# A change to a kernel

A Trainium2 kernel in raw Bass. Each change is traced through the code before it is run; then its result is given, and at the end why.

## The inputs

From the reference program:

~~~python
kernel_name = 'mk_decoder_preln_d1_seqx_r4_86ef7a'
~~~

The reference program's inputs, by name, type and shape:

~~~text
x: float32 [16, 128, 1024]
ctx_4096: float32 [16, 128, 1024]
L0_attn_weight_qkv: float32 [6144, 1024]
L0_attn_weight_proj: float32 [1024, 4096]
L0_xattn_Wq: float32 [1024, 1024]
L0_xattn_bq: float32 [1024]
L0_xattn_Wk: float32 [1024, 1024]
L0_xattn_bk: float32 [1024]
L0_xattn_Wv: float32 [1024, 1024]
L0_xattn_bv: float32 [1024]
L0_xattn_interference: float32 [16, 4, 4]
L0_xattn_amp: float32 [1]
L0_xattn_Wo: float32 [1024, 1024]
L0_xattn_bo: float32 [1024]
L0_ffn_U_top: float32 [1024, 64]
L0_ffn_S_top: float32 [64]
L0_ffn_Vh_top: float32 [64, 1024]
L0_ffn_U_tail: float32 [1024, 960]
L0_ffn_S_tail: float32 [960]
L0_ffn_Vh_tail: float32 [960, 1024]
L0_ffn_U_tail_r: float32 [1024, 4]
L0_ffn_S_tail_r: float32 [4]
L0_ffn_Vh_tail_r: float32 [4, 1024]
L0_ffn_alpha: float32 [64]
L0_ffn_beta: float32 [64]
L0_ffn_D: float32 [4]
L0_ffn_R: float32 [4, 4]
L0_ffn_bias: float32 [1024]
~~~

## The kernel

This version passes the check below. Parts that the changes do not touch are left out, as marked.

~~~python
import numpy as np
import concourse.bass as bass
from concourse import mybir
from contextlib import ExitStack
F32 = mybir.dt.float32
F32R = mybir.dt.float32r
ALU = mybir.AluOpType
ACT = mybir.ActivationFunctionType
AX = mybir.AxisListType
P = 128
D = 1024
KC = D // P
HALF = 512
TOKENS = 2048
TILES = 4
BT = TILES * P
BLOCKS = TOKENS // BT
EPS = 1e-5
MASKED = -1e30
SEQ = 16
KVH = 8
QPG = 4
HD = 128
# ... lines 24 to 29 stand in the diff
MS = 4
# ... lines 31 to 38 stand in the diff
        nc.tensor.matmul(out, ah, bl, start=False, stop=False)
        ins = nc.tensor.matmul(out, al, bh, start=False, stop=(last and i == len(parts) - 1))
    return ins
def tile_of(array, index):
    return array[bass.ds(index, 1)].rearrange("a p n -> (a p) n")
class Constants:
    IDENT_READY = 4
    MASKS_READY = 8
    def __init__(self, nc, ctx, sems, ident, causal_t, coef, bias_qkv, eps, b_nat, inter_rows, inter_all, amp_col, s_sb, s_all, alpha, beta):
        def sb(name, shape):
            return ctx.enter_context(nc.sbuf_tensor(f"set_{name}", shape, F32))
        def sem(name):
            return sems.enter_context(nc.semaphore(f"set_{name}"))
        self.nc, self.ident, self.causal_t, self.coef = nc, ident, causal_t, coef
        self.bias_qkv, self.eps = bias_qkv, eps
        self.b_nat, self.inter_rows, self.inter_all, self.amp_col = b_nat, inter_rows, inter_all, amp_col
        self.s_sb, self.s_all, self.alpha, self.beta = s_sb, s_all, alpha, beta
        self.ab = sb("ab", [R_TOP, 2])
        self.mix = sb("mix", [P, CH, P])
        self.same_i = sb("same_i", [P, CH, MS, 2, MS])
        self.inter = sb("inter", [P, CH, MS])
        self.amp = sb("amp", [P, 1])
        self.amp01 = sb("amp01", [P, 1])
        self.same_hd = sb("same_hd", [P, 2 * DK])
        self.same_m = sb("same_m", [P, MS])
        self.mix_rows = sb("mix_rows", [P, CH, MS])
        self.bias_raw = sb("bias_raw", [P, CH, 3])
        self.causal = sb("causal", [P, P])
        self.small_loaded = sem("small_loaded")
        self.masks_built = sem("masks_built")
        self.steps = sem("steps")
        self.bias_mixed = sem("bias_mixed")
    def load(self, sp):
        sp.dma_start(self.inter[:], self.inter_rows).then_inc(self.small_loaded, 16)
        sp.dma_start(self.amp[:], self.amp_col).then_inc(self.small_loaded, 16)
        sp.dma_start(self.bias_raw[:], self.b_nat).then_inc(self.small_loaded, 16)
        sp.dma_start(self.coef[:], self.inter_all).then_inc(self.small_loaded, 16)
        sp.dma_start(self.s_sb[:], self.s_all).then_inc(self.small_loaded, 16)
        sp.dma_start(self.ab[:, 0:1], self.alpha).then_inc(self.small_loaded, 16)
        sp.dma_start(self.ab[:, 1:2], self.beta).then_inc(self.small_loaded, 16)
    def masks(self, pool):
        masks_built, ident, causal, same_hd = self.masks_built, self.ident, self.causal, self.same_hd
# ... lines 81 to 136 left out
    def bias(self, pe, bias_ps):
        pe.wait_ge(self.steps, self.MIX_READY)
        pe.wait_ge(self.small_loaded, 112)
        for c in range(CH):
            ins = self.nc.tensor.matmul(bias_ps[:, c * 3:c * 3 + 3], self.mix[:, c], self.bias_raw[:, c],
                                        start=True, stop=True)
        ins.then_inc(self.bias_mixed, 1)
    def take_bias(self, dve, bias_ps, s_masked):
        dve.wait_ge(self.bias_mixed, 1)
        self.nc.vector.tensor_copy(self.bias_qkv[:].rearrange("p c w -> p (c w)"), bias_ps[:, 0:CH * 3]
# ... lines 147 to 166 stand in the diff
        self.moments_done = sem("moments_done")
        self.std_done = sem("std_done")
        self.rstd_done = sem("rstd_done")
        self.normal = sem("normal")
        self.turned = sem("turned")
        self.hi_done = sem("hi_done")
        self.lo_done = sem("lo_done")
    def moments(self, dve, b, tiles=range(TILES)):
        nc = self.nc
        for t in tiles:
            dve.wait_ge(self.loaded[t], b * 16 + 16)
# ... lines 178 to 186 left out
    def prepare(self, act, function, i):
        self.nc.scalar.activation(self.table[:, i:i + 1], self.eps[:], function)
# ... lines 189 to 201 left out
        t, half = r // 2, r % 2
# ... lines 203 to 208 left out
        t, half = r // 2, r % 2
        return a[:, 4 * half:4 * half + 4, t * P:(t + 1) * P]
    def high(self, act, b, r, bank):
        act.wait_ge(self.turned, b * self.GROUPS + (r + 1))
        self.nc.scalar.activation(self.part(self.xh, r), bank[:].rearrange("p (k n) -> p k n", k=4), ACT.Copy
                                  ).then_inc(self.hi_done, 1)
# ... lines 215 to 219 left out
    def __init__(self, b, g, par, proj=True, attn=True, nxt=True, next_g=None, cross=False, norm=False,
                 steady=True):
        self.b, self.g, self.par = b, g, par
        self.n = b * 8 + g
        self.m = self.n + (-1)
        self.proj, self.attn = proj, attn
        self.nxt = nxt
        self.next_g = g + 1 if next_g is None else next_g
        self.cross = cross
        self.norm = norm
        self.steady = steady
        self.splits = attn and not steady
        self.attn_g = 7 if cross else g + (-1)
        self.attn_b = b + (-1) if cross else b
def unrolled(first_block, step):
    first_block()
    step(Step(0, 0, 0, attn=False, steady=False))
    for b in range(BLOCKS):
        last = b == BLOCKS - 1
        for g in range(1, 7):
            step(Step(b, g, g % 2, steady=not last))
        if not last:
            step(Step(b, 7, 1, next_g=0, norm=True))
            step(Step(b + 1, 0, 0, cross=True))
# ... lines 244 to 250 stand in the diff
        def sb(name, shape, dt=F32):
            return ctx.enter_context(nc.sbuf_tensor(name, shape, dt))
        def bank(name):
# ... lines 254 to 260 stand in the diff
        ph, pl = (a[:].rearrange("p (h r) n -> p h (r n)", h=QPG) for a in halves)
        last_ph, last_pl = (a[:].rearrange("p (h r) n -> p h (r n)", h=QPG) for a in (ln.xh, ln.xl))
        kT = sb("sa_kT", [P, 2, BT])
        qT = sb("sa_qT", [P, 2, QPG, BT])
        vT = sb("sa_vT", [P, BT])
# ... lines 266 to 273 left out
        oh = sb("sa_oh", [P, TILES, QPG * P], F32R)
        ol = sb("sa_ol", [P, TILES, QPG * P], F32R)
        raw = sb("sa_raw", [P, D])
        term = sb("sa_term", [P, HALF])
        foldh = sb("sa_foldh", [P, D], F32R)
# ... lines 279 to 286 stand in the diff
        wraw_loaded = [sem(f"sa_wraw_loaded{i}") for i in range(3)]
        praw_loaded = [sem(f"sa_praw_loaded{i}") for i in range(QPG)]
        acc_loaded = [sem(f"sa_acc_loaded{t}") for t in range(TILES)]
        x1_stored = [sem(f"sa_x1_stored{t}") for t in range(TILES)]
# ... lines 291 to 293 left out
        p_split = sem("sa_p_split")
# ... lines 295 to 301 left out
        exp_done = sem("sa_exp_done")
# ... lines 303 to 308 left out
        pr_done = sem("sa_pr_done")
        pr_free = sem("sa_pr_free")
        raw_loaded = sem("sa_raw_loaded")
# ... lines 312 to 317 stand in the diff
        fold_stored = sem("sa_fold_stored")
        HEAD_MIXES = 2 * MS - 1
        MIXES = 2 * HEAD_MIXES
        FOLDS = 3 * CH
        last_oh, last_ol = (a[:, 1:3].rearrange("p a (t x) -> p (a t) x", t=TILES // 2) for a in (wh, wl))
        def quad_part(a, q):
# ... lines 324 to 331 stand in the diff
        @block.sync
        def _(sp):
            def weights(g, n, u):
                sp.wait_ge(w_split, n * U + (u + 1))
                sp.dma_start(wraw[:, u % 3], tile_of(wqkv, g * U + u)).then_inc(wraw_loaded[u % 3], 16)
            def load_x(b):
                for t in range(TILES):
                    sp.dma_start(ln.x[:, t], tile_of(x_rows, b * TILES + t)).then_inc(ln.loaded[t], 16)
            def load_acc(b):
                for t in range(TILES):
                    sp.dma_start(acc[:, t], tile_of(x_rows, b * TILES + t)).then_inc(acc_loaded[t], 16)
# ... lines 343 to 349 left out
            def first_weights(u):
                sp.wait_ge(fold_stored, 32 * (FOLDS + 1))
                first = CH * [1, 0, 2][u]
                sp.dma_start(f32(wh[:, u]), tile_of(w_folded_hi, first)).then_inc(next_w_loaded[u], 16)
                sp.dma_start(f32(wl[:, u]), tile_of(w_folded_lo, first)).then_inc(next_w_loaded[u], 16)
            def load_factor(s, i):
                if s.splits:
                    sp.wait_ge(fold_split, tile_number(s, i))
                    sp.dma_start(raw[:], tile_of(factors[i], s.attn_g)).then_inc(raw_loaded, 16)
            def store_factor(s, i):
                if s.splits:
                    sp.wait_ge(fold_split, tile_number(s, i + 1))
                    sp.dma_start(tile_of(factors_hi[i], s.attn_g), f32(foldh[:])).then_inc(fold_stored, 16)
                    sp.dma_start(tile_of(factors_lo[i], s.attn_g), f32(foldl[:])).then_inc(fold_stored, 16)
            def step(s):
# ... lines 365 to 375 stand in the diff
                if s.proj:
                    for h in range(QPG):
                        sp.wait_ge(p_split, s.n * QPG + (h + 1))
                        sp.dma_start(praw[:, h], tile_of(wproj, s.g * QPG + h)).then_inc(praw_loaded[h], 16)
# ... lines 380 to 392 left out
                if s.steady:
                    sp.wait_ge(fold_split, s.m + 1)
                    sp.dma_start(tile_of(w_folded_hi, s.m), f32(foldh[:])).then_inc(fold_stored, 16)
                    sp.dma_start(tile_of(w_folded_lo, s.m), f32(foldl[:])).then_inc(fold_stored, 16)
                if s.proj and not s.attn:
                    load_acc(0)
                if s.cross or not s.proj:
                    for t in range(TILES):
                        if t == TILES - 1 and not s.proj:
                            store_factor(s, 1)
                        sp.wait_ge(pr_free, s.m * PR + (2 * t + 4))
                        sp.dma_start(tile_of(x1, s.attn_b * TILES + t), acc[:, t]).then_inc(x1_stored[t], 16)
                if s.cross:
                    for t in range(TILES):
# ... lines 407 to 415 stand in the diff
        @block.gpsimd
        def _(pool):
            pool.sem_inc(w_split, 3)
            pool.sem_inc(p_split, QPG)
            pool.sem_inc(mix_steps, MIXES)
            consts.masks(pool)
            def weights(n, u):
                pool.wait_ge(w_hi, n * U + (u + 1))
                nc.gpsimd.tensor_tensor(wl[:, u % 3], wraw[:, u % 3], f32(wh[:, u % 3]), ALU.subtract
                                        ).then_inc(w_split, 1)
# ... lines 426 to 605 left out
        def _(act):
            act.sem_inc(u_copied, 2)
            act.sem_inc(fold_stored, 32)
            def weights(n, u):
# ... lines 610 to 620 stand in the diff
                dst = [kT[:, s.par], vT[:]] + [qT[:, s.par, h] for h in range(QPG)]
                def copy_unit(u):
                    if not s.proj:
                        return
                    act.wait_ge(u_done, n * U + (u + 1))
                    nc.scalar.activation(dst[u], u_ps[u % 2][:], ACT.Copy).then_inc(u_copied, 1)
# ... lines 627 to 798 left out
class CrossStep:
    def __init__(self, n):
        self.n, self.m = n, n - 1
        self.b, self.g = n // CH, n % CH
        self.proj = n < BLOCKS * CH
        self.attn = n > 0
        self.attn_b, self.attn_g = self.m // CH, self.m % CH
        self.next = n + 1 < BLOCKS * CH
        self.next_g = (self.g + 1) % CH
        self.more = self.proj and self.b < BLOCKS - 1
        self.first = self.g == 0 and self.proj
# ... lines 810 to 817 stand in the diff
    PAIRS = SLOTS // 2
    PC = P // PAIRS
# ... lines 820 to 825 stand in the diff
    DP = 32
    SH = SLOTS // 2
    VW = 2 * (DK + DP)
    with ExitStack() as ctx:
        def sb(name, shape, dt=F32):
            return ctx.enter_context(nc.sbuf_tensor(name, shape, dt))
        def psum(name, cols=HALF):
# ... lines 833 to 839 stand in the diff
        craw = sb("ca_craw", [P, BT])
# ... lines 841 to 843 left out
        kh = sb("ca_kh", [P, BT], F32R)
        kl = sb("ca_kl", [P, BT], F32R)
        qh = sb("ca_qh", [P, BT], F32R)
        ql = sb("ca_ql", [P, BT], F32R)
        kstack = sb("ca_kstack", [PARTS * PC, PAIRS, 2, BT], F32R)
        qstack = sb("ca_qstack", [PARTS * PC, PAIRS, BT], F32R)
        vT = sb("ca_vT", [P, BT])
        v = sb("ca_v", [P, TILES * PAIRS, VW])
# ... lines 852 to 855 left out
        total = sb("ca_total", [P, 2, SLOTS])
# ... lines 857 to 864 stand in the diff
        acc_loaded = [sem(f"ca_acc_loaded{t}") for t in range(TILES)]
# ... lines 866 to 872 left out
        u_hi = sem("ca_u_hi")
        u_free = sem("ca_u_free")
        v_turned = sem("ca_v_turned")
        v_placed = sem("ca_v_placed")
        k_hi_stored = sem("ca_k_hi_stored")
        k_lo_stored = sem("ca_k_lo_stored")
        q_hi_stored = sem("ca_q_hi_stored")
        q_lo_stored = sem("ca_q_lo_stored")
        cleared = sem("ca_cleared")
        k_stacked = sem("ca_k_stacked")
        q_stacked = sem("ca_q_stacked")
# ... lines 884 to 886 left out
        exp_done = sem("ca_exp_done")
# ... lines 888 to 895 left out
        pr_done = sem("ca_pr_done")
        x_free = sem("ca_x_free")
# ... lines 898 to 903 stand in the diff
            return o_ps if (t, half) == (TILES - 1, 1) else x_ps
        def turn_bank(i, b):
            if b and i < EARLY:
                return o_ps[:]
# ... lines 908 to 913 stand in the diff
                first = CH * WHICH[u]
                sp.dma_start(f32(wh[:, u]), tile_of(w_folded_hi, g + first)).then_inc(w_loaded[u], 16)
                sp.dma_start(f32(wl[:, u]), tile_of(w_folded_lo, g + first)).then_inc(w_loaded[u], 16)
            def next_weights(s, u):
                if s.next:
                    sp.wait_ge(u_done, s.n * U + 1 + unit_order(s.n, u))
                    weights(u, s.next_g)
            def load(b, dst, sem_of_tile, ts):
                for t in ts:
                    sp.dma_start(dst[:, t], tile_of(x1_by_i, b * TILES + t)).then_inc(sem_of_tile[t], 16)
# ... lines 924 to 926 left out
            def stack_keys(a, part):
                by_slot = part.rearrange("(r w d) n -> w d r n", w=2, d=DK)
                for w in range(2):
                    rows = slice(a * PC + w * DK, a * PC + (w + 1) * DK)
                    sp.dma_start(f32(kstack[rows, :, w]), by_slot[w]).then_inc(k_stacked, 16)
            def stack_queries(a, part):
                sp.dma_start(f32(qstack[a * PC:(a + 1) * PC]), part.rearrange("(r p) n -> p r n", p=PC)
                             ).then_inc(q_stacked, 16)
            def store_x2(s, t):
                sp.wait_ge(x_free, s.m * PR + (2 * t + 3))
                sp.dma_start(tile_of(x2, s.attn_b * TILES + t), acc[:, t]).then_inc(x2_stored[t], 16)
            def load_out(s):
                sp.wait_ge(ow_split, s.n + 1)
                sp.dma_start(owraw[:], tile_of(wo, s.g)).then_inc(owraw_loaded, 16)
# ... lines 941 to 947 stand in the diff
                    next_weights(STEPS[s.m], 2)
                if after_closing:
                    store_x2(STEPS[s.m], TILES - 1)
                if s.more:
                    load_context(s.b + 1, s.g)
                if s.proj:
                    if s.attn:
                        load_out(s)
                    if after_closing:
                        load_acc(s.b, 1)
# ... lines 958 to 1003 stand in the diff
                        store_x2(s, 1)
                        load_acc(s.b, 0)
# ... lines 1006 to 1041 left out
        def _(pe):
            pe.sem_inc(pr_done, 1)
            def turn_x(b, i, m):
                r = TURNS[i]
                t, half = r // 2, r % 2
                bank = turn_bank(i, b)
# ... lines 1048 to 1055 left out
                else:
                    pe.wait_ge(x_free, m * PR + (i - EARLY))
                for k in range(4):
                    ins = nc.tensor.transpose(bank[:, k * P:(k + 1) * P],
                                              ln.x[:, t, (4 * half + k) * P:(4 * half + k + 1) * P], ident[:])
# ... lines 1061 to 1067 stand in the diff
                            pe.wait_ge(w_loaded[u], n * 32 + 32)
                            pe.wait_ge(u_free, n * U + 1 + unit_order(n, u))
                        if u == 0 and s.first:
                            pe.wait_ge(c_split, s.b * KC + (k + 1))
                        if u == 1 and s.first and k % 4 == 0:
# ... lines 1073 to 1077 left out
                        ins = three_passes(nc, u_ps[(n * U + unit_order(n, u)) % 2][:],
                                           [(wh[:, u, k * P:(k + 1) * P], wl[:, u, k * P:(k + 1) * P], bh, bl)],
                                           first=k == 0, last=k == KC - 1)
# ... lines 1081 to 1088 left out
                def turn_v():
                    if not s.attn:
                        return
                    pe.wait_ge(u_free, n * U + 2)
                    pe.wait_ge(probsT_ready, m * TILES + 1)
                    for t in range(TILES):
                        ins = nc.tensor.transpose(t_ps[:, t * P:(t + 1) * P], vT[:, t * P:(t + 1) * P], ident[:])
                    ins.then_inc(v_turned, 1)
                def scores(t):
                    if not s.attn:
# ... lines 1099 to 1105 stand in the diff
                                               kstack[:, r, :, t * P:(t + 1) * P], start=True, stop=True)
                    ins.then_inc(s_done, 1)
                def turn_probs(t):
# ... lines 1109 to 1114 left out
                    for j in range(SLOTS):
                        ins = nc.tensor.transpose(t_ps[:, j * P:(j + 1) * P], probs[:, t % 2, j], ident[:])
                    ins.then_inc(probs_turned, 1)
# ... lines 1118 to 1202 left out
        def _(act):
            act.sem_inc(probsT_ready, 1)
            act.sem_inc(exp_done, 2)
# ... lines 1206 to 1209 left out
            def high_x(b, i):
                act.wait_ge(ln.turned, b * ln.GROUPS + (i + 1))
                nc.scalar.activation(ln.part(ln.xh, TURNS[i]), turn_bank(i, b).rearrange("p (k n) -> p k n", k=4),
                                     ACT.Copy).then_inc(ln.hi_done, 1)
            def step(s):
                n, m = s.n, s.m
# ... lines 1216 to 1224 stand in the diff
                                         bias=bias_qkv[:, s.g, w:w + 1]).then_inc(u_hi, 1)
                def out_weights():
                    if not s.attn:
                        return
                    act.wait_ge(pr_done, m * PR + 1)
# ... lines 1230 to 1260 left out
                if not s.attn:
                    ln.prepare(act, ACT.Sqrt, 0)
                    ln.deviations(act, 0)
                    ln.prepare(act, ACT.Exp, 1)
# ... lines 1265 to 1270 stand in the diff
                high_now(2)
                exps(0, 0)
# ... lines 1273 to 1300 left out
        def _(dve):
# ... lines 1302 to 1309 left out
            def step(s):
# ... lines 1311 to 1449 left out
                add_projected(3, 0)
                next_normal(1)
# ... lines 1452 to 1458 stand in the diff
        def sb(name, shape, dt=F32):
# ... lines 1460 to 1471 stand in the diff
        v_rows = sb("ff_vrows", [STACK, D])
        v_stack = sb("ff_vstack", [STACK, D], F32R)
        d_stack = sb("ff_dstack", [STACK, D], F32R)
# ... lines 1475 to 1491 stand in the diff
        s_steps = sem("ff_s_steps")
        delta_mm = sem("ff_delta_mm")
# ... lines 1494 to 1512 left out
        def _(sp):
# ... lines 1514 to 1516 left out
            sp.wait_ge(cleared, 2)
# ... lines 1518 to 1527 stand in the diff
                sp.wait_ge(x2_stored[t], 16 * BLOCKS)
            for t in range(TILES):
                sp.dma_start(ln.x[:, t], x2[t]).then_inc(ln.loaded[t], 16)
            for k in range(KC):
                sp.wait_ge(v_used, k + 1)
                sp.dma_start(f32(vh_sb[:, k]), v_hi[k, :, HALF:D]).then_inc(v_loaded[k // 2], 16)
                sp.dma_start(f32(vl_sb[:, k]), v_lo[k, :, HALF:D]).then_inc(v_loaded[k // 2], 16)
            def load_acc(b, t):
                sp.wait_ge(stored[t], b * 16 + STORED)
                sp.dma_start(acc[:, t], tile_of(x2, b * TILES + t)).then_inc(acc_loaded[t], 16)
# ... lines 1538 to 1540 left out
            with sp.Fori(0, BLOCKS - 1) as b:
# ... lines 1542 to 1548 left out
                load_acc(b, 3)
            for t in range(TILES):
                load_acc(BLOCKS - 1, t)
# ... lines 1552 to 1565 stand in the diff
                    ic, half = (first + w) // 2, w % 2
# ... lines 1567 to 1586 stand in the diff
            for k in range(KC):
                pe.wait_ge(v_loaded[k // 2], 64)
                factors(8, k, range(8))
# ... lines 1590 to 1595 left out
            def project(b, t):
                pe.wait_ge(ln.lo_done, b * ln.GROUPS + (2 * t + 2))
                for half in range(2):
                    use = 2 * t + half
                    pe.wait_ge(y_free, b * YB + (use + 1))
                    cols = slice(half * HALF, (half + 1) * HALF)
# ... lines 1602 to 1624 left out
            def high(b, *rs):
                for r in rs:
                    ln.high(act, b, r, turn_ps[r % 4])
# ... lines 1628 to 1715 left out
def decoder_layer(nc, a, out):
    x1 = nc.dram_tensor("x1", (TOKENS // P, P, D), F32, kind="Internal").ap()
    x2 = nc.dram_tensor("x2", (TOKENS // P, P, D), F32, kind="Internal").ap()
    w_folded_hi = nc.dram_tensor("w_folded_hi", (3 * CH, P, D), F32, kind="Internal").ap()
    w_folded_lo = nc.dram_tensor("w_folded_lo", (3 * CH, P, D), F32, kind="Internal").ap()
    k_parts = nc.dram_tensor("k_parts", (2, P, BT), F32, kind="Internal").ap()
    q_parts = nc.dram_tensor("q_parts", (2, P, BT), F32, kind="Internal").ap()
    u_hi, u_lo, v_hi, v_lo = [nc.dram_tensor(name, (KC, P, D), F32, kind="Internal").ap()
                              for name in ("u_hi", "u_lo", "v_hi", "v_lo")]
    with ExitStack() as sems, ExitStack() as ctx:
        def sb(name, shape, stack=ctx, dt=F32):
            return stack.enter_context(nc.sbuf_tensor(name, shape, dt))
        ident = sb("ident", [P, P])
# ... lines 1729 to 1734 stand in the diff
            causal_t = sb("causal_t", [P, QW], first_phases)
            s_sb = sb("s_sb", [P, KC], first_phases)
            coef = sb("coef", [P, CH, MS, 2, MS], first_phases)
            small_inputs = {"b_nat": a["b_nat"], "inter_rows": a["inter_rows"], "inter_all": a["inter_all"],
                            "amp_col": a["amp_col"], "s_sb": s_sb, "s_all": a["s_all"], "alpha": a["alpha"],
# ... lines 1740 to 1752 stand in the diff
    g = {}
    g["x_rows"] = c(np.transpose(i["x"], (1, 0, 2))).reshape(TOKENS // P, P, D)
    w = i["L0_attn_weight_qkv"].reshape(KVH, QPG + 2, HD, KC, P)[:, [QPG, QPG + 1] + list(range(QPG))]
    g["wqkv"] = c(np.transpose(w, (0, 1, 4, 3, 2))).reshape(KVH * (QPG + 2), P, D)
    g["wproj"] = c(i["L0_attn_weight_proj"].T).reshape(KVH * QPG, P, D)
# ... lines 1758 to 1765 left out
    ctx = np.transpose(i["ctx_4096"].reshape(BLOCKS, BT, KC, P), (0, 2, 3, 1))
# ... lines 1767 to 1793 left out
~~~

## The check

Each version is built for the chip and then run in the instruction-level simulator with its race detector on. The run must end, and the outputs must be finite and agree with the reference within bounds. A version can fail by a data race, a semaphore race, a deadlock, NaN or inf, wrong values, a read of memory that it has not written, or a refusal by the build. The simulator fills memory that was never written with NaN and refuses most reads of bytes that still belong to an earlier tile. The race detector takes semaphore waits and drains, with what follows from them, as order. Queue order serves between TensorE's matmuls and transposes, except in the row-tile case below; on another engine it does not order a compute instruction's write after an earlier compute instruction's read, whatever the distance. It also counts as data races, when nothing orders them, two engines on one PSUM bank and 32-partition quadrant, reads included; two matmuls from different row tiles of one tiling mode into one bank and quadrant; and two Pool instructions in which different Q7 cores both read or both write the same 16 partitions, the cores being counted from each operand's start partition. A wait on an engine's compute instruction covers its earlier compute instructions. Most reads of SBUF or PSUM bytes last written under another tensor's name are refused, padding included.

## Change 1, to the kernel above

~~~diff
--- before.py
+++ after.py
@@ -24,6 +24,7 @@
 SELF_SCALE = 1.0 / HD ** 0.5
 QW = 32
 QUADS = P // QW
+EARLY_ROWS = P - P // BLOCKS
 CH = D // P
 SLOTS = 8
 DK = 16
@@ -31,8 +32,23 @@
 CROSS_SCALE = 1.0 / DK ** 0.5
 R_TOP = 64
 R_INT = 4
+AHEAD = 3
+IN_TAIL = 7
+U_GROUP = [0, 1, 2, 3, 3, 4, 4, 5]
+TAIL = {1: (0, 0), 2: (0, 1), 3: (1, 0), 4: (1, 1), 7: (2, 0), 9: (2, 1), 10: (3, 0), 12: (3, 1), 13: (4, 0), 15: (4, 1),
+        17: (5, 0), 18: (5, 1), 19: (6, 0), 20: (6, 1), 21: (0, 2), 22: (0, 3), 23: (1, 2)}
 def f32(ap):
     return ap.bitcast(F32)
+def factor_part(shared, k):
+    three, token_halves = shared
+    if k < AHEAD:
+        return [a[:, k] for a in three]
+    return [a[:].rearrange("p (h r) n -> p h (r n)", r=2)[:, k - AHEAD] for a in token_halves]
+def factor_pass(nc, out, v_halves, u_halves, k, w, first, last=False):
+    rows = slice((w // 2) * P, (w // 2 + 1) * P)
+    cols = slice((w % 2) * HALF, (w % 2 + 1) * HALF)
+    return three_passes(nc, out, [(v_halves[0][:, k, rows], v_halves[1][:, k, rows],
+                                   u_halves[0][:, cols], u_halves[1][:, cols])], first=first, last=last)
 def three_passes(nc, out, parts, first=True, last=True):
     for i, (ah, al, bh, bl) in enumerate(parts):
         nc.tensor.matmul(out, ah, bh, start=(first and i == 0), stop=False)
@@ -147,20 +163,20 @@
                                    ).then_inc(s_masked, 1)
 class NormBuffers:
     GROUPS = 2 * TILES
-    def __init__(self, nc, ctx, sems, tag, eps, offset=None, halves=None):
+    def __init__(self, nc, ctx, sems, tag, eps, x, halves, offset=None):
         self.nc, self.eps, self.offset = nc, eps, offset
         def sb(name, shape, dt=F32):
             return ctx.enter_context(nc.sbuf_tensor(f"{tag}_{name}", shape, dt))
         def sem(name):
             return sems.enter_context(nc.semaphore(f"{tag}_{name}"))
-        self.x = sb("x", [P, TILES, D])
+        self.x = x
         self.stats = sb("stats", [P, TILES, 12])
         self.mv = sb("mv", [P, TILES, 2])
         self.std = sb("std", [P, TILES])
         self.idle = sb("idle", [P, 1])
         self.table = sb("table", [P, 2])
         self.rstd = sb("rstd", [P, TILES])
-        self.xh, self.xl = halves or (sb("xh", [P, KC, BT], F32R), sb("xl", [P, KC, BT], F32R))
+        self.xh, self.xl = halves
         self.loaded = [sem(f"x_loaded{t}") for t in range(TILES)]
         self.offset_added = sem("offset_added") if offset is not None else None
         self.stats_done = sem("stats_done")
@@ -244,7 +260,8 @@
     step(Step(BLOCKS - 1, 7, 1, nxt=False, steady=False))
     step(Step(BLOCKS - 1, 8, 0, proj=False, nxt=False, steady=False))
 def self_attention_phase(nc, sems, ident, causal_t, coef, bias_qkv, eps, small_inputs, x_rows, wqkv, wproj, w_turned, w_folded_hi, w_folded_lo, x1,
-                         s_sb, factors, factors_hi, factors_lo, halves, wh, wl, ctxT, next_w_loaded):
+                         s_sb, factors, factors_hi, factors_lo, tokens, token_halves, halves, wh, wl, ctxT,
+                         next_w_loaded, u_ps, wide_ps):
     U = 2 + QPG
     PR = TILES * 2
     with ExitStack() as ctx:
@@ -254,7 +271,7 @@
             return ctx.enter_context(nc.psum_tensor(name, [P, HALF], F32))
         def sem(name):
             return sems.enter_context(nc.semaphore(name))
-        ln = NormBuffers(nc, ctx, sems, "sa_ln", eps)
+        ln = NormBuffers(nc, ctx, sems, "sa_ln", eps, tokens, token_halves)
         acc = sb("sa_acc", [P, TILES, D])
         wraw = sb("sa_wraw", [P, 3, D])
         praw = sb("sa_praw", [P, QPG, D])
@@ -279,8 +296,7 @@
         foldl = sb("sa_foldl", [P, D], F32R)
         mixed = f32(foldl[:])
         consts = Constants(nc, ctx, sems, ident, causal_t, coef, bias_qkv, eps, **small_inputs)
-        u_ps = [bank(f"sa_u{i}") for i in range(2)]
-        pr_ps = [bank(f"sa_pr{i}") for i in range(2)]
+        pr_ps = [wide_ps[:, half * HALF:(half + 1) * HALF] for half in range(2)]
         s_ps, v_ps = bank("sa_s"), bank("sa_vt")
         o_ps = [bank(f"sa_o{i}") for i in range(2)]
         turn_ps = [s_ps, o_ps[0], o_ps[1], v_ps]
@@ -312,6 +328,7 @@
         mix_steps = sem("sa_mix_steps")
         raw_scaled = sem("sa_raw_scaled")
         context_loaded = sem("sa_context_loaded")
+        tokens_early = sem("sa_tokens_early")
         context_hi = sem("sa_context_hi")
         fold_hi = sem("sa_fold_hi")
         fold_split = sem("sa_fold_split")
@@ -324,8 +341,9 @@
             return a.rearrange("p t (h q n) -> p (t h) q n", q=QUADS, n=QW)[:, :, q]
         def quad_bank(q):
             return turn_ps[q][:].rearrange("p (k n) -> p k n", n=QW)
+        x1_by_i = x1.rearrange("t p n -> (t p) n").rearrange("(j i) n -> i j n", i=SEQ)
         def raw_context(k):
-            return ln.x[:, k // 2, (k % 2) * HALF:(k % 2 + 1) * HALF]
+            return praw[:, k // 2, (k % 2) * HALF:(k % 2 + 1) * HALF]
         def tile_number(s, i):
             return s.m * 2 + (i - FOLDS)
         block = ctx.enter_context(nc.Block())
@@ -365,11 +383,16 @@
                 load_factor(s, 0)
                 if s.proj and not s.nxt:
                     sp.wait_ge(ln.turned, BLOCKS * ln.GROUPS)
-                    for k in range(KC):
-                        sp.dma_start(raw_context(k), tile_of(ctxT, k)).then_inc(context_loaded, 16)
+                    for t in range(TILES):
+                        sp.wait_ge(x1_stored[t], 16 * (BLOCKS - 1))
+                    for t in range(TILES):
+                        sp.dma_start(tokens[0:EARLY_ROWS, t], tile_of(x1_by_i, t)[0:EARLY_ROWS]).then_inc(tokens_early, 16)
                 if not s.proj:
                     sp.wait_ge(u_done, s.n * U)
                     first_weights(0)
+                    for k in range(KC):
+                        sp.wait_ge(p_split, s.n * QPG + (k // 2 + 1))
+                        sp.dma_start(raw_context(k), tile_of(ctxT, k)).then_inc(context_loaded, 16)
                 if s.steady:
                     sp.wait_ge(mix_steps, s.m * MIXES + MIXES)
                     sp.dma_start(raw[:], tile_of(w_turned, s.m)).then_inc(raw_loaded, 16)
@@ -407,9 +430,7 @@
                         sp.wait_ge(x1_stored[t], s.b * 16)
                         sp.dma_start(acc[:, t], tile_of(x_rows, s.b * TILES + t)).then_inc(acc_loaded[t], 16)
             unrolled(first_block, step)
-            sp.wait_ge(pr_done, BLOCKS * 8 * PR + 1)
-            first_weights(2)
-            first_weights(1)
+            sp.wait_ge(tokens_early, 16 * TILES)
             for t in range(TILES):
                 sp.wait_ge(x1_stored[t], 16 * BLOCKS)
             sp.wait_ge(fold_stored, 32 * (FOLDS + 2 * KC + 1))
@@ -610,11 +631,15 @@
                 act.wait_ge(wraw_loaded[u % 3], n * 32 + (16 * (u // 3) + 16))
                 nc.scalar.activation(wh[:, u % 3], wraw[:, u % 3], ACT.Copy).then_inc(w_hi, 1)
             def first_block():
-                for u in range(3):
-                    weights(0, u)
                 act.wait_ge(consts.steps, 1)
+                ln.prepare(act, ACT.Sqrt, 0)
+                weights(0, 0)
                 ln.deviations(act, 0)
-                for r in range(8):
+                weights(0, 1)
+                for r in range(4):
+                    ln.high(act, 0, r, turn_ps[r % 4])
+                weights(0, 2)
+                for r in range(4, 8):
                     ln.high(act, 0, r, turn_ps[r % 4])
             def step(s):
                 n, m = s.n, s.m
@@ -810,8 +835,8 @@
         self.closing = self.attn and self.attn_g == CH - 1
         self.last = self.g == CH - 1 and self.more
 def cross_attention_phase(nc, sems, ident, bias_qkv, eps, x1, ctxT, w_folded_hi, w_folded_lo, wo, k_parts, q_parts,
-                          x2, x2_stored, context_halves, wh, wl, uf_hi, uf_lo, vf_hi, vf_lo, ahead_loaded,
-                          w_loaded):
+                          x2, x2_stored, tokens, token_halves, context_halves, wh, wl, uf_hi, uf_lo, vf_hi, vf_lo, ahead_loaded,
+                          u_loaded, w_loaded, u_ps, s_ps):
     PR = TILES * 2
     U = 3
     WHICH = [1, 0, 2]
@@ -820,6 +845,7 @@
     PARTS = 3
     KSTACK = 16 * PARTS * 2
     QSTACK = 16 * PARTS
+    QPLACED = QSTACK * PAIRS
     STEPS = [CrossStep(n) for n in range(BLOCKS * CH + 1)]
     TURNS = [0, 2, 4, 6, 1, 3, 5, 7]
     EARLY = 2
@@ -833,7 +859,7 @@
             return ctx.enter_context(nc.psum_tensor(name, [P, cols], F32))
         def sem(name):
             return sems.enter_context(nc.semaphore(name))
-        ln = NormBuffers(nc, ctx, sems, "ca_ln", eps)
+        ln = NormBuffers(nc, ctx, sems, "ca_ln", eps, tokens, token_halves)
         acc = sb("ca_acc", [P, TILES, D])
         ch = [context_halves[0], sb("ca_ch", [P, KC, BT], F32R)]
         cl = [context_halves[1], sb("ca_cl", [P, KC, BT], F32R)]
@@ -857,8 +883,6 @@
         inv = sb("ca_inv", [P, 2, SLOTS])
         oh = sb("ca_oh", [P, 2, P], F32R)
         ol = sb("ca_ol", [P, 2, P], F32R)
-        u_ps = [psum(f"ca_u{i}") for i in range(2)]
-        s_ps = psum("ca_s", 2 * HALF)
         t_ps = psum("ca_t", 2 * HALF)
         o_ps = psum("ca_o_ps")
         x_ps = psum("ca_x")
@@ -898,6 +922,8 @@
         x1_by_i = x1.rearrange("t p n -> (t p) n").rearrange("(j i) n -> i j n", i=SEQ)
         block = ctx.enter_context(nc.Block())
         first_banks = [x_ps[:], o_ps[:], s_ps[:, 0:HALF], s_ps[:, HALF:2 * HALF], t_ps[:, 0:HALF], t_ps[:, HALF:2 * HALF]]
+        shared = ((wh, wl), token_halves)
+        tail_banks = [u_ps[0][:], u_ps[1][:], s_ps[:, 0:HALF], s_ps[:, HALF:2 * HALF]]
         def unit_order(n, u):
             return u if n else [0, 2, 1][u]
         def pr_bank(t, half):
@@ -908,6 +934,10 @@
             if b:
                 return [x_ps, o_ps][i % 2][:]
             return first_banks[i % len(first_banks)]
+        def place_queries(queue, a, part):
+            for r in range(PAIRS):
+                queue.dma_start(f32(qstack[a * PC:(a + 1) * PC, r]), f32(part[r * PC:(r + 1) * PC])
+                                ).then_inc(q_stacked, 16)
         @block.sync
         def _(sp):
             def weights(u, g):
@@ -941,7 +971,10 @@
             def load_acc(b, t):
                 sp.wait_ge(x2_stored[t], b * 16)
                 load(b, acc, acc_loaded, [t])
-            load(0, ln.x, ln.loaded, range(TILES))
+            for t in range(TILES):
+                sp.dma_start(tokens[EARLY_ROWS:P, t], tile_of(x1_by_i, t)[EARLY_ROWS:P]).then_inc(ln.loaded[t], 16)
+            weights(2, 0)
+            weights(1, 0)
             for s in STEPS:
                 after_closing = s.n > CH and s.g == 1
                 if s.attn and s.proj:
@@ -958,46 +991,55 @@
                     next_weights(s, 0)
                     sp.wait_ge(u_hi, s.n * 2 + 1)
                     sp.dma_start(k_parts[0], f32(kh[:])).then_inc(k_hi_stored, 16)
+                    if after_closing:
+                        load_acc(s.b, 2)
                     sp.wait_ge(u_free, s.n * U + 3)
                     sp.dma_start(k_parts[1], f32(kl[:])).then_inc(k_lo_stored, 16)
                     if after_closing:
-                        load_acc(s.b, 2)
+                        load_acc(s.b, 3)
                     if s.attn:
                         sp.wait_ge(s_done, s.m * TILES + TILES)
+                        sp.wait_ge(k_hi_stored, s.n * 16 + 16)
+                        stack_keys(0, k_parts[0])
+                        sp.wait_ge(u_hi, s.n * 2 + 2)
+                        sp.dma_start(q_parts[0], f32(qh[:])).then_inc(q_hi_stored, 16)
+                        stack_keys(2, k_parts[0])
+                        sp.wait_ge(u_free, s.n * U + 4)
+                        sp.dma_start(q_parts[1], f32(ql[:])).then_inc(q_lo_stored, 16)
+                        sp.wait_ge(k_lo_stored, s.n * 16 + 16)
+                        stack_keys(1, k_parts[1])
+                        sp.wait_ge(q_hi_stored, s.n * 16)
+                        stack_queries(0, q_parts[0])
+                        stack_queries(1, q_parts[0])
+                        sp.wait_ge(q_lo_stored, s.n * 16)
+                        stack_queries(2, q_parts[1])
                     else:
                         sp.wait_ge(cleared, 1)
-                    sp.wait_ge(k_hi_stored, s.n * 16 + 16)
-                    stack_keys(0, k_parts[0])
-                    if after_closing:
-                        load_acc(s.b, 3)
-                    sp.wait_ge(u_hi, s.n * 2 + 2)
-                    sp.dma_start(q_parts[0], f32(qh[:])).then_inc(q_hi_stored, 16)
-                    stack_keys(2, k_parts[0])
-                    sp.wait_ge(u_free, s.n * U + 3 + unit_order(s.n, 1))
-                    sp.dma_start(q_parts[1], f32(ql[:])).then_inc(q_lo_stored, 16)
-                    sp.wait_ge(k_lo_stored, s.n * 16 + 16)
-                    stack_keys(1, k_parts[1])
-                    sp.wait_ge(q_hi_stored, s.n * 16 + 16)
-                    stack_queries(0, q_parts[0])
-                    stack_queries(1, q_parts[0])
-                    sp.wait_ge(q_lo_stored, s.n * 16 + 16)
-                    stack_queries(2, q_parts[1])
+                        sp.wait_ge(k_hi_stored, 16)
+                        stack_keys(0, k_parts[0])
+                        stack_keys(2, k_parts[0])
+                        sp.wait_ge(k_lo_stored, 16)
+                        stack_keys(1, k_parts[1])
+                        sp.wait_ge(u_hi, 2)
+                        place_queries(sp, 1, qh)
+                        sp.wait_ge(u_free, 5)
+                        place_queries(sp, 2, ql)
                     if not s.attn:
                         load_out(s)
                         load(0, acc, acc_loaded, range(TILES))
                     next_weights(s, 1)
-                if s.more and 1 <= s.g <= TILES:
+                if s.more and s.g in (0, 2, 3, 4):
                     sp.wait_ge(ln.turned, s.b * ln.GROUPS + ln.GROUPS)
-                    load(s.b + 1, ln.x, ln.loaded, [s.g - 1])
+                    load(s.b + 1, ln.x, ln.loaded, [max(s.g - 1, 0)])
                 if s.b == BLOCKS - 1 and 1 <= s.g <= KC // 2:
                     for k in (2 * s.g - 2, 2 * s.g - 1):
                         for half, part in zip(context_halves, (vf_hi, vf_lo)):
                             sp.dma_start(f32(half[:, k]), part[k, :, 0:HALF]).then_inc(ahead_loaded, 16)
                 if not s.proj:
                     sp.wait_ge(u_done, s.n * U)
-                    for k in range(U):
-                        sp.dma_start(f32(wh[:, k]), uf_hi[k]).then_inc(ahead_loaded, 16)
-                        sp.dma_start(f32(wl[:, k]), uf_lo[k]).then_inc(ahead_loaded, 16)
+                    for k in range(IN_TAIL):
+                        for half, part in zip(factor_part(shared, k), (uf_hi, uf_lo)):
+                            sp.dma_start(f32(half), part[k]).then_inc(u_loaded[U_GROUP[k]], 16)
                 if s.closing:
                     if s.proj:
                         store_x2(s, 0)
@@ -1061,7 +1103,18 @@
                 ins.then_inc(ln.turned, 1)
             def step(s):
                 n, m = s.n, s.m
+                def factor_pieces(numbers):
+                    for k, w in [TAIL[i] for i in numbers if i in TAIL]:
+                        pe.wait_ge(ahead_loaded, 16 * 2 * KC)
+                        pe.wait_ge(u_loaded[U_GROUP[k]], 32 * U_GROUP.count(U_GROUP[k]))
+                        if k == 0 and w < 2:
+                            pe.wait_ge(u_free, n * U + 2)
+                        elif k == 0:
+                            pe.wait_ge(exp_done, (m * TILES + TILES) * 2 + 2)
+                        factor_pass(nc, tail_banks[w], context_halves, factor_part(shared, k), k, w, first=k == 0)
                 def pieces(*numbers):
+                    if not s.proj:
+                        factor_pieces(numbers)
                     for i in numbers if s.proj else ():
                         u, k = i // KC, i % KC
                         if k == 0:
@@ -1099,7 +1152,7 @@
                         return
                     if t == 0:
                         pe.wait_ge(k_stacked, n * KSTACK)
-                        pe.wait_ge(q_stacked, n * QSTACK)
+                        pe.wait_ge(q_stacked, QPLACED + m * QSTACK)
                     pe.wait_ge(exp_done, (m * TILES + t) * 2 + 2)
                     for r in range(PAIRS):
                         ins = nc.tensor.matmul(s_ps[:, r * 2 * P:(r + 1) * 2 * P], qstack[:, r, t * P:(t + 1) * P],
@@ -1216,9 +1269,14 @@
                 def high_unit(u, dst, hi_stored, lo_stored):
                     if not s.proj:
                         return
-                    if s.attn:
+                    if s.attn and u == 0:
                         act.wait_ge(hi_stored, n * 16)
                         act.wait_ge(lo_stored, n * 16)
+                    elif s.attn and m == 0:
+                        act.wait_ge(q_stacked, QPLACED)
+                    elif s.attn:
+                        act.wait_ge(hi_stored, m * 16)
+                        act.wait_ge(lo_stored, m * 16)
                     act.wait_ge(u_done, n * U + 1 + unit_order(n, u))
                     w = WHICH[u]
                     nc.scalar.activation(dst[:], u_ps[(n * U + unit_order(n, u)) % 2][:], ACT.Identity,
@@ -1265,6 +1323,8 @@
                     high_unit(0, kh, k_hi_stored, k_lo_stored)
                     high_now(*range(ln.GROUPS))
                     high_unit(1, qh, q_hi_stored, q_lo_stored)
+                    act.wait_ge(u_hi, 2)
+                    place_queries(act, 0, qh)
                     context_high(1, 0)
                     return
                 out_weights()
@@ -1452,7 +1512,7 @@
                 add_projected(3, 1)
             for s in STEPS:
                 step(s)
-def ffn_phase(nc, sems, ident, eps, x2, x2_stored, halves, u_first, bo, v_hi, v_lo, u_hi, u_lo, ahead_loaded,
+def ffn_phase(nc, sems, ident, eps, x2, x2_stored, tokens, token_halves, halves, u_first, bo, v_hi, v_lo, u_hi, u_lo, ahead_loaded, u_loaded, two_ps, wide_ps,
               u_rT, vh_r, s_r, d_r, r_mat, bias, out):
     STACK = 3 * 32
     with ExitStack() as ctx:
@@ -1460,12 +1520,10 @@
             return ctx.enter_context(nc.sbuf_tensor(name, shape, dt))
         def sem(name):
             return sems.enter_context(nc.semaphore(name))
-        AHEAD = 3
         bo_sb = sb("ff_bo", [P, D])
-        ln = NormBuffers(nc, ctx, sems, "ff_ln", eps, offset=bo_sb, halves=halves)
+        ln = NormBuffers(nc, ctx, sems, "ff_ln", eps, tokens, halves, offset=bo_sb)
         acc = sb("ff_acc", [P, TILES, D])
-        uh_rest = sb("ff_uh", [P, KC - AHEAD, D], F32R)
-        ul_rest = sb("ff_ul", [P, KC - AHEAD, D], F32R)
+        u_rest = [sb(f"ff_u{part}", [P, D], F32R) for part in "hl"]
         small = sb("ff_small", [R_INT, 2])
         urT_sb = sb("ff_urT", [R_INT, D])
         r_cols = sb("ff_r", [R_INT, STACK])
@@ -1475,17 +1533,17 @@
         bias_sb = sb("ff_bias", [P, D])
         weh = sb("ff_weh", [P, KC, D], F32R)
         wel = sb("ff_wel", [P, KC, D], F32R)
-        banks = [ctx.enter_context(nc.psum_tensor(f"ff_ps{i}", [P, HALF], F32)) for i in range(8)]
+        banks = [two_ps[0][:], two_ps[1][:], wide_ps[:, 0:HALF], wide_ps[:, HALF:2 * HALF]]
+        banks += [ctx.enter_context(nc.psum_tensor(f"ff_ps{i}", [P, HALF], F32))[:] for i in range(4, 8)]
         turn_ps, y_ps = banks[0:4], banks[4:8]
         vh_sb, vl_sb = halves
         def u_part(k):
-            if k < AHEAD:
-                return u_first[0][:, k], u_first[1][:, k]
-            return uh_rest[:, k - AHEAD], ul_rest[:, k - AHEAD]
+            if k < IN_TAIL:
+                return factor_part((u_first, token_halves), k)
+            return [a[:] for a in u_rest]
         cleared = sem("ff_cleared")
         small_loaded = sem("ff_small_loaded")
         biases_loaded = sem("ff_biases_loaded")
-        u_loaded = [sem(f"ff_u_loaded{i}") for i in range(KC - AHEAD)]
         v_loaded = [sem(f"ff_v_loaded{i}") for i in range(KC // 2)]
         v_used = sem("ff_v_used")
         acc_loaded = [sem(f"ff_acc_loaded{t}") for t in range(TILES)]
@@ -1518,10 +1576,9 @@
             for i in range(3):
                 sp.dma_start(r_cols[:, 32 * i:32 * i + R_INT], r_mat).then_inc(small_loaded, 16)
                 sp.dma_start(v_rows[32 * i:32 * i + R_INT], vh_r).then_inc(small_loaded, 16)
-            for k in range(AHEAD, KC):
-                uh, ul = u_part(k)
-                sp.dma_start(f32(uh), u_hi[k]).then_inc(u_loaded[k - AHEAD], 16)
-                sp.dma_start(f32(ul), u_lo[k]).then_inc(u_loaded[k - AHEAD], 16)
+            for k in range(IN_TAIL, KC):
+                for half, part in zip(u_part(k), (u_hi, u_lo)):
+                    sp.dma_start(f32(half), part[k]).then_inc(u_loaded[U_GROUP[k]], 16)
             sp.dma_start(bo_sb[:], bo).then_inc(biases_loaded, 16)
             sp.dma_start(bias_sb[:], bias).then_inc(biases_loaded, 16)
             for t in range(TILES):
@@ -1552,14 +1609,12 @@
         @block.tensor
         def _(pe):
             def factors(first, k, ws):
-                uh, ul = u_part(k)
                 for w in ws:
-                    cols = slice((w % 2) * HALF, (w % 2 + 1) * HALF)
-                    rows = slice((w // 2) * P, (w // 2 + 1) * P)
+                    if first == 0 and (k, w) in TAIL.values():
+                        continue
                     if k == 0 and first:
                         pe.wait_ge(we_split, w + 1)
-                    ins = three_passes(nc, banks[w][:], [(vh_sb[:, k, rows], vl_sb[:, k, rows], uh[:, cols], ul[:, cols])],
-                                       first=k == 0, last=False)
+                    ins = factor_pass(nc, banks[w][:], halves, u_part(k), k, w, first=k == 0)
                 return ins
             def deltas(first):
                 for w in range(8):
@@ -1567,20 +1622,23 @@
                     nc.tensor.matmul(banks[w][:], v_stack[:, ic * P:(ic + 1) * P],
                                      d_stack[:, half * HALF:(half + 1) * HALF], start=False, stop=True
                                      ).then_inc(we_done, 1)
-            pe.wait_ge(ahead_loaded, 16 * (2 * KC + 2 * AHEAD))
-            factors(0, 0, range(6))
+            pe.wait_ge(ahead_loaded, 16 * 2 * KC)
+            for k in range(AHEAD):
+                pe.wait_ge(u_loaded[U_GROUP[k]], 32 * U_GROUP.count(U_GROUP[k]))
+                factors(0, k, (2, 3, 4, 5))
             pe.wait_ge(s_steps, DELTA_PARTS)
             for half in range(2):
                 ins = nc.tensor.matmul(banks[6 + half][0:STACK, :], r_cols[:], urT_sb[:, half * HALF:(half + 1) * HALF],
                                        start=True, stop=True)
             ins.then_inc(delta_mm, 1)
-            factors(0, 1, range(6))
+            for k in range(AHEAD, IN_TAIL):
+                pe.wait_ge(u_loaded[U_GROUP[k]], 32 * U_GROUP.count(U_GROUP[k]))
+                factors(0, k, (2, 3, 4, 5))
             pe.wait_ge(stack_split, 2)
-            factors(0, 0, (6, 7)).then_inc(v_used, 1)
-            factors(0, 1, (6, 7)).then_inc(v_used, 1)
-            for k in range(2, KC):
-                if k >= AHEAD:
-                    pe.wait_ge(u_loaded[k - AHEAD], 32)
+            for k in range(IN_TAIL):
+                factors(0, k, (6, 7)).then_inc(v_used, 1)
+            for k in range(IN_TAIL, KC):
+                pe.wait_ge(u_loaded[U_GROUP[k]], 32 * U_GROUP.count(U_GROUP[k]))
                 factors(0, k, range(8)).then_inc(v_used, 1)
             pe.wait_ge(stack_split, 3)
             deltas(0)
@@ -1729,6 +1787,10 @@
         bias_qkv = sb("bias_qkv", [P, CH, 3])
         eps = sb("eps", [P, 1])
         halves = [sb(f"halves_{part}", [P, KC, BT], dt=F32R) for part in "hl"]
+        token_halves = [sb(f"token_halves_{part}", [P, KC, BT], dt=F32R) for part in "hl"]
+        tokens = sb("tokens", [P, TILES, D])
+        two_ps = [ctx.enter_context(nc.psum_tensor(f"two_ps{i}", [P, HALF], F32)) for i in range(2)]
+        wide_ps = ctx.enter_context(nc.psum_tensor("wide_ps", [P, 2 * HALF], F32))
         wh, wl = [sb(f"three_w{part}", [P, 3, D], dt=F32R) for part in "hl"]
         next_w_loaded = [sems.enter_context(nc.semaphore(f"next_w_loaded{u}")) for u in range(3)]
         with ExitStack() as first_phases:
@@ -1740,13 +1802,15 @@
                             "beta": a["beta"]}
             self_attention_phase(nc, sems, ident, causal_t, coef, bias_qkv, eps, small_inputs, a["x_rows"], a["wqkv"], a["wproj"],
                                  a["w_turned"], w_folded_hi, w_folded_lo, x1, s_sb, (a["uT"], a["vh"]),
-                                 (u_hi, v_hi), (u_lo, v_lo), halves, wh, wl, a["ctxT"], next_w_loaded)
+                                 (u_hi, v_hi), (u_lo, v_lo), tokens, token_halves, halves, wh, wl, a["ctxT"],
+                                 next_w_loaded, two_ps, wide_ps)
         ahead_loaded = sems.enter_context(nc.semaphore("ahead_loaded"))
+        u_loaded = [sems.enter_context(nc.semaphore(f"u_loaded{k}")) for k in range(max(U_GROUP) + 1)]
         x2_stored = [sems.enter_context(nc.semaphore(f"x2_stored{t}")) for t in range(TILES)]
         cross_attention_phase(nc, sems, ident, bias_qkv, eps, x1, a["ctxT"], w_folded_hi, w_folded_lo, a["wo"],
-                              k_parts, q_parts, x2, x2_stored, halves, wh, wl, u_hi, u_lo, v_hi, v_lo, ahead_loaded,
-                              next_w_loaded)
-        ffn_phase(nc, sems, ident, eps, x2, x2_stored, halves, (wh, wl), a["bo"], v_hi, v_lo, u_hi, u_lo, ahead_loaded,
+                              k_parts, q_parts, x2, x2_stored, tokens, token_halves, halves, wh, wl, u_hi, u_lo, v_hi, v_lo, ahead_loaded,
+                              u_loaded, next_w_loaded, two_ps, wide_ps)
+        ffn_phase(nc, sems, ident, eps, x2, x2_stored, tokens, token_halves, halves, (wh, wl), a["bo"], v_hi, v_lo, u_hi, u_lo, ahead_loaded, u_loaded, two_ps, wide_ps,
                   a["u_rT"], a["vh_r"], a["s_r"], a["d_r"], a["r_mat"], a["ffn_bias"], out)
 def layouts(i):
     c = np.ascontiguousarray
~~~

### Trace

1. The hunks, in the diff's order.
- Globals: `EARLY_ROWS`, `AHEAD`, `IN_TAIL`, `U_GROUP`, `TAIL`, `factor_part`, `factor_pass`.
- `NormBuffers` takes `x` and `halves` from outside.
- Self phase: banks `two_ps`/`wide_ps`; `raw_context` moves to `praw`; early load of rows 0:96 of `tokens` under `tokens_early`; `first_weights(2)`/`(1)` removed; ACT `first_block` reordered.
- Cross phase: late rows 96:128; `weights(2,0)`, `weights(1,0)`; `place_queries` at n=0; `q_stacked` and `q_*_stored` counts; x and acc loads moved; seven u factors loaded in the tail; `factor_pieces` on PE.
- FFN: `banks` partly shared, `u_rest`, `u_loaded` groups, new factor order.
- `decoder_layer`: outer allocations and arguments.

2. Does memory fit? `tokens` (16 KiB) and `token_halves` (32 KiB) replace equal per-phase buffers in self and cross. In FFN, x moves out, `uh_rest`/`ul_rest` (2 x 5 x 4 = 40 KiB) go, and `u_rest` (8) plus `token_halves` (32) come: net 0. PSUM: self 2+2+4, cross 2+2+2+1+1, FFN 4+4, each 8 banks. `wide_ps[:, 0:HALF]` is exactly one 2 KiB bank.

3. Early tokens. BLOCKS = 4, so EARLY_ROWS = 128-32 = 96. Tile t of `x1_by_i` holds row 16j+t, and j<96 gives rows below 1536, which are blocks 0 to 2. `x1_stored[t] >= 48` needs three stores. The fourth is issued on the same SP queue only in step 32, so it cannot supply the count. Its rows start at 1536, disjoint from the read. Overwriting `tokens` follows `ln.turned >= 32`, the same guard the old context load into `ln.x` had. SP waits `tokens_early >= 64` before leaving. Cross then fills 96:128 with one increment of 16 per tile, matching `b * 16 + 16` in `moments`.

4. Context in `praw`. `praw[:, k // 2, half]` has 4 x 2 slots of 512 columns, all eight k. The wait is `p_split >= 128 + k//2 + 1`, so 129 to 132. The initial 4 plus 32 x 4 splits gives 132, so slot h has been split for n=31. Could a context consumer wait in step 31 for a load now issued in step 32, or could a praw split sit behind factor 1? The consumers' lines are left out. The printed load waits in this step for `fold_split`, `u_done >= 192`, `fold_stored` and `p_split`, none shown to depend on the context.

5. Removed `pr_done` wait with `first_weights(2)`/`(1)`. `wh[:, 1:3]` holds `last_oh` until the end of the self phase. The loads now stand after the block, so the wait is not needed. `CH * WHICH[u]` with [1,0,2] names the same tiles, and each `next_w_loaded[u]` still gets 32 before n=0. The final `fold_stored` wait stays.

6. ACT `first_block`. `weights(0,1)` and `weights(0,2)` need only `wraw` loads whose `w_split` credit of 3 is preset. `ln.prepare` follows `consts.steps >= 1`, as the former use of eps did. Highs 0 to 3 use four different banks, and 4 to 7 come after them, so the sole insertion between them waits on nothing from PE.

7. Query placement. PAIRS = 4, PC = 32. `qstack[a*32:(a+1)*32, r]` from `part[r*32:(r+1)*32]` is the old "(r p) n -> p r n" mapping. Each a gives 4 x 16 = 64, three give 192 = QPLACED. ACT waits its own `u_hi >= 2` before the DMA reads `qh`; SP waits `u_hi` 2 and `u_free` 5 (2 preset + 3 units). PE at n=1 waits 192, the full total of both queues, and at n=2 waits 240. Could n=1's stack increments fill in? SP issues them after `s_done >= 4`, hence after PE passed 192.

8. Reuse of qh/ql. At n=1, `s.attn and m == 0` waits `q_stacked >= 192`, covering reads of both. At n=2 the waits are 16, with one store made at n=1; at n=31, 480 from thirty stores. SP's `n * 16` after storing at n matches. `u_free >= n*3+4` is preset 2 plus two units, so the q low part is done. The k side keeps n*16. `cleared` is not waited on by ACT, but the clearing's operands are left out; `qstack` is fully written in 96 rows, while `kstack` needs zeros in its other w halves.

9. Moved x loads. `g in (0,2,3,4)` gives tiles 0,1,2,3 once each. At g=0, `ln.turned >= b*8+8`: SP has already waited for the query unit of that step, which consumes all turned x, so no cycle forms. The acc loads for tiles 2 and 3 stand after the stores of those tiles, each behind `x2_stored[t]`.

10. Tail loads at n=32. `u_done >= 96` means every unit has read `wh`, `wl` and `ln.xh`/`ln.xl`. k=0..2 go to the three weight slots, k=3..6 to four 1024-column rows of each token half. Groups receive 32, 32, 32, 64, 64, matching `32 * count`; FFN's k=7 gives group 5 its 32. `ahead_loaded` is 4 x 2 x 2 x 16 = 256 = 16*2*8. SP reaches these with no wait on step 32's PE work.

11. Tail matmuls. Piece 1, (0,0), waits `u_free >= 98`: preset 2 plus 96 units, so ACT and DVE have left both u banks. Piece 21, (0,2), waits `exp_done >= (124+4)*2+2 = 258`: preset 2 plus 256, so `s_ps` is free. Is the last exp dependent on PE work behind piece 21? The order of calls in that step is left out; the printed numbers put 21 to 23 at the end of the 24. The Trainium skill's PSUM page says a starting matmul clears bits of its whole bank; each w has its own bank, so no group loses its sum.

12. FFN coverage. w=0,1: k=0..6 in the tail, k=7 in `range(IN_TAIL, KC)`. w=2: k=0,1 in the tail, 2..7 later. w=3: k=0 in the tail, 1..7 later. w=4,5: 0..7. w=6,7: after `stack_split >= 2`, 0..7. Each starts once at k=0. `v_used` k+1 rises after (6,7), behind all reads of slot k. The second set uses first=8, so nothing is skipped. Its u operands stay intact because FFN's `ln` uses `halves`. `tail_banks[w]` equals `banks[w]` for w=0..3, under one tensor name.

13. No fault follows from the printed lines. The riskiest new access is the tail matmul into `s_ps`, closed by `exp_done` 258; next is `qh` reuse, closed by `q_stacked` 192. The residual risk is the hidden placement of context consumers and of the late pieces, where a cycle would be a hang. The forecast is a pass.

Verdict before the run: it passes the check (chance of passing: 79 in 100).

### Result

The version passed the check. It also gave the right result on a Trainium2 chip.

## Why change 1 passed

A near version read memory that it had not written, or went out of bounds:

~~~text
RuntimeError: Attempt to read data for psum tensor ff_ps3 (id: 18) accessed memory that's potentially conflicting with
  - ca_s (line 860, 
~~~

From that version to this one (the hunks that bear on the fault; 5 others are left out):

~~~diff
--- before.py
+++ after.py
@@ -885,6 +884,4 @@
         oh = sb("ca_oh", [P, 2, P], F32R)
         ol = sb("ca_ol", [P, 2, P], F32R)
-        u_ps = [psum(f"ca_u{i}") for i in range(2)]
-        s_ps = psum("ca_s", 2 * HALF)
         t_ps = psum("ca_t", 2 * HALF)
         o_ps = psum("ca_o_ps")
@@ -1537,5 +1534,6 @@
         weh = sb("ff_weh", [P, KC, D], F32R)
         wel = sb("ff_wel", [P, KC, D], F32R)
-        banks = [ctx.enter_context(nc.psum_tensor(f"ff_ps{i}", [P, HALF], F32)) for i in range(8)]
+        banks = [two_ps[0][:], two_ps[1][:], wide_ps[:, 0:HALF], wide_ps[:, HALF:2 * HALF]]
+        banks += [ctx.enter_context(nc.psum_tensor(f"ff_ps{i}", [P, HALF], F32))[:] for i in range(4, 8)]
         turn_ps, y_ps = banks[0:4], banks[4:8]
         vh_sb, vl_sb = halves
@@ -1792,4 +1790,6 @@
         token_halves = [sb(f"token_halves_{part}", [P, KC, BT], dt=F32R) for part in "hl"]
         tokens = sb("tokens", [P, TILES, D])
+        two_ps = [ctx.enter_context(nc.psum_tensor(f"two_ps{i}", [P, HALF], F32)) for i in range(2)]
+        wide_ps = ctx.enter_context(nc.psum_tensor("wide_ps", [P, 2 * HALF], F32))
         wh, wl = [sb(f"three_w{part}", [P, 3, D], dt=F32R) for part in "hl"]
         next_w_loaded = [sems.enter_context(nc.semaphore(f"next_w_loaded{u}")) for u in range(3)]
@@ -1810,6 +1810,6 @@
         cross_attention_phase(nc, sems, ident, bias_qkv, eps, x1, a["ctxT"], w_folded_hi, w_folded_lo, a["wo"],
                               k_parts, q_parts, x2, x2_stored, tokens, token_halves, halves, wh, wl, u_hi, u_lo, v_hi, v_lo, ahead_loaded,
-                              u_loaded, next_w_loaded)
-        ffn_phase(nc, sems, ident, eps, x2, x2_stored, tokens, token_halves, halves, (wh, wl), a["bo"], v_hi, v_lo, u_hi, u_lo, ahead_loaded, u_loaded,
+                              u_loaded, next_w_loaded, two_ps, wide_ps)
+        ffn_phase(nc, sems, ident, eps, x2, x2_stored, tokens, token_halves, halves, (wh, wl), a["bo"], v_hi, v_lo, u_hi, u_lo, ahead_loaded, u_loaded, two_ps, wide_ps,
                   a["u_rT"], a["vh_r"], a["s_r"], a["d_r"], a["r_mat"], a["ffn_bias"], out)
 def layouts(i):
~~~

The change opens accumulation groups in the cross phase and finishes them in the FFN phase. `factor_pieces` starts w=0..3 with `first=k == 0` into `tail_banks`. The FFN skips the pairs in `TAIL.values()` and adds to the same sums with `start=False`.

Both phases must therefore address those banks under one tensor name. `banks = [two_ps[0][:], two_ps[1][:], wide_ps[:, 0:HALF], wide_ps[:, HALF:2 * HALF]]` does so, since the cross phase receives the same tensors as `u_ps` and `s_ps`.

The near version wrote the last two under `ca_s` and continued under fresh `ff_ps` tensors. In its first FFN loop, k=0 skips (0,2) and (0,3) and starts w=4 and w=5; k=1 skips (1,2). The first matmul that adds to an older sum is then (1,3), on `ff_ps3`. That fits the message, which names `ff_ps3` against `ca_s`; the exact instruction is likely, as the message does not print it.

The deciding rule, that most reads of bytes last written under another tensor's name are refused, comes from the check's text and the message. The PSUM page ties the accumulate bits to physical banks, so the near version's sums might survive on a chip if the banks coincide; not run.

The trace in hindsight. Step 12 decided it: beside the coverage count of every (k, w) pair it states that `tail_banks[w]` equals `banks[w]` "under one tensor name", and that shared name is what the near version lacked. Step 13 ranked the `exp_done` 258 wait as the riskiest access and did not name the tensor identity. The recounts hold: 192 for `q_stacked`, 98 for `u_free`, 258 for `exp_done`, 256 for `ahead_loaded`. Steps 4, 8, 9 and 11 rested partly on left-out lines: the context consumers, the clearing of `kstack`, the store of tile 2 before its acc load, the order of the late pieces, and the preset 2 of `u_free`, which was inferred. The result settles the doubts of hang and of unwritten reads for this version.

To carry over. When an accumulation group is started in one phase and continued in the next, check that both phases use the same PSUM tensor and not merely the same bank, and count every (k, w) pair once across the two.
